# A change to a kernel

A Trainium2 kernel in raw Bass. Each change is traced through the code before it is run; then its result is given, and at the end why.

## The inputs

From the reference program:

~~~python
kernel_name = 'mk_vit_tower_cls_d4_tok_img768_r4_22caa5'
~~~

The reference program's inputs, by name, type and shape:

~~~text
x: float32 [64, 3, 84, 84]
cls_tok: float32 [1, 1, 192]
L0_tok_conv_w: float32 [192, 3, 16, 16]
L0_tok_conv_b: float32 [192]
L0_tok_pos_table: float32 [1024, 192]
L0_attn_qA: float32 [192, 48]
L0_attn_qB: float32 [48, 192]
L0_attn_kA: float32 [192, 48]
L0_attn_kB: float32 [48, 192]
L0_attn_vA: float32 [192, 48]
L0_attn_vB: float32 [48, 192]
L0_attn_o_w: float32 [192, 192]
L0_ffn_gate_w: float32 [192, 32]
L0_ffn_gate_b: float32 [32]
L0_ffn_w1: float32 [32, 192, 768]
L0_ffn_b1: float32 [32, 768]
L0_ffn_w2: float32 [32, 768, 192]
L0_ffn_b2: float32 [32, 192]
L1_attn_qkv_w: float32 [2304, 192]
L1_attn_proj_w: float32 [192, 768]
L1_attn_proj_b: float32 [192]
L1_attn_tab_kv: float32 [30, 64]
L1_attn_tab_kh: float32 [30, 64]
L1_attn_tab_vv: float32 [30, 64]
L1_attn_tab_vh: float32 [30, 64]
L1_ffn_Wg: float32 [192, 8]
L1_ffn_W1: float32 [8, 192, 768]
L1_ffn_b1: float32 [8, 768]
L1_ffn_W2: float32 [8, 768, 192]
L1_ffn_b2: float32 [8, 192]
L2_attn_qkv_w: float32 [576, 192]
L2_attn_proj_w: float32 [192, 192]
L2_attn_proj_b: float32 [192]
L2_attn_rand_matrix: float32 [12, 16, 32]
L2_ffn_ln1_g: float32 [192]
L2_ffn_ln1_b: float32 [192]
L2_ffn_in_w: float32 [576, 192]
L2_ffn_in_b: float32 [576]
L2_ffn_out_w: float32 [192, 192]
L2_ffn_out_b: float32 [192]
L2_ffn_mlp_w1: float32 [192, 768]
L2_ffn_mlp_b1: float32 [768]
L2_ffn_mlp_w2: float32 [768, 192]
L2_ffn_mlp_b2: float32 [192]
L2_ffn_ln2_g: float32 [192]
L2_ffn_ln2_b: float32 [192]
L2_ffn_gate_w: float32 [4, 192]
L2_ffn_gate_b: float32 [4]
L2_ffn_exp_w1: float32 [4, 192, 768]
L2_ffn_exp_b1: float32 [4, 768]
L2_ffn_exp_w2: float32 [4, 768, 192]
L2_ffn_exp_b2: float32 [4, 192]
L3_attn_Wq: float32 [192, 192]
L3_attn_bq: float32 [192]
L3_attn_Wk: float32 [192, 192]
L3_attn_bk: float32 [192]
L3_attn_Wv: float32 [192, 192]
L3_attn_bv: float32 [192]
L3_attn_Wo: float32 [192, 192]
L3_attn_bo: float32 [192]
L3_ffn_g1: float32 [192]
L3_ffn_b1: float32 [192]
L3_ffn_g2: float32 [192]
L3_ffn_b2: float32 [192]
L3_ffn_Wr: float32 [192]
L3_ffn_br: float32 []
L3_ffn_Wq: float32 [192, 192]
L3_ffn_bq: float32 [192]
L3_ffn_Wk: float32 [192, 192]
L3_ffn_bk: float32 [192]
L3_ffn_Wv: float32 [192, 192]
L3_ffn_bv: float32 [192]
L3_ffn_Wo: float32 [192, 192]
L3_ffn_bo: float32 [192]
L3_ffn_Wm: float32 [192, 192]
L3_ffn_bm: float32 [192]
L3_ffn_W1: float32 [192, 768]
L3_ffn_bf1: float32 [768]
L3_ffn_W2: float32 [768, 192]
L3_ffn_bf2: float32 [192]
~~~

## The kernel

This version passes the check below. Parts that the changes do not touch are left out, as marked.

~~~python
import numpy as np
import concourse.bass as bass
from concourse import mybir
from contextlib import ExitStack
F32 = mybir.dt.float32
F32R = mybir.dt.float32r
I32 = mybir.dt.int32
ALU = mybir.AluOpType
ACT = mybir.ActivationFunctionType
AX = mybir.AxisListType
D = 192
DA = 128
DB = D - DA
IMG, SLOT = 64, 26
SIDE = 5
TOK = IMG * SLOT
TILES = TOK // 128
HID = 768
HC = HID // 128
PIX = 768
# ... lines 21 to 26 stand in the diff
class Signal:
    def __init__(self, sem, at):
        self.sem, self.at = sem, at
class Attention:
    def __init__(self, dram, kind, H, d, G, qk, qcol, vcol, C, dve_steps, scale=1.0, bias=None, vb=None, ob=None,
                 no=2, R=96, NC=2, low_rank=False, mix=False):
        self.dram, self.kind, self.H, self.d, self.G = dram, kind, H, d, G
        self.qk, self.qcol, self.vcol, self.C, self.dve_steps = qk, qcol, vcol, C, dve_steps
        self.scale, self.bias, self.vb, self.ob, self.no = scale, bias, vb, ob, no
        self.no_q = 4 if kind == "performer" else NC
        self.R, self.NC, self.HCH, self.low_rank, self.mix = R, NC, H // NC, low_rank, mix
class Columns:
    def __init__(self, spec):
        self.at, self.n = {}, 0
        for name, width in spec:
            self.at[name] = (self.n, width)
            self.n += width
    def __getitem__(self, name):
        a, w = self.at[name]
        return slice(a, a + w)
    def lo(self, name):
# ... lines 48 to 54 stand in the diff
                     ("ln_L2f1", 4), ("ln_L2f2", 4), ("ln_L3f1", 4), ("ln_L3f2", 4),
                     ("L0_g", 64), ("L1_g", 16), ("L2_g", 8), ("L3_r", 4),
                     ("L0_b2", D), ("L1_b2", D), ("L2e_b2", D),
                     ("rand", 2 * D), ("tabk", 40), ("tabv", 64)])
ROW_COLS = Columns([("ones", 128), ("L0_gb", 32), ("L1_gb", 8), ("L2_gb", 4),
                    ("L3_br", 2), ("L2m_b2", D), ("L3_b2", D),
                    ("L3_bo", D), ("L3_bm", D)])
def vit_tower(nc, a, out, stop=99):
    ctx = ExitStack()
    def sb(name, shape, dt=F32, scope=None):
        return (scope or ctx).enter_context(nc.sbuf_tensor(name, shape, dt))
    def pb(name):
        return ctx.enter_context(nc.psum_tensor(name, [128, 512], F32))
    signals = {}
    def signal(name, start=START):
        signals[name] = Signal(ctx.enter_context(nc.semaphore(name)), start)
        return signals[name]
    with ctx:
        h_tok = sb("h_tok", [128, TILES, D])
        y_tok = sb("y_tok", [128, TILES, D])
        n_tok = sb("n_tok", [128, TILES, D])
# ... lines 76 to 80 left out
        shp = sb("shp", [128, SHAPE_COLS.n])
        dat = sb("dat", [128, DATA_COLS.n])
        row = sb("row", [1, ROW_COLS.n])
        gate = sb("gate", [128, TILES, 32])
        gate_t = feat[0:32, 1, :]
        gsc = feat[:, 0, :].rearrange("p (k n) -> p k n", k=4)
# ... lines 87 to 89 left out
        sml = sb("sml", [128, 160])
# ... lines 91 to 98 left out
        w2 = [sb(f"w2_{j}", [128, HC, 2 * D], F32R, ex) for j in range(2)]
# ... lines 100 to 118 left out
        at = ExitStack()
# ... lines 120 to 133 left out
        p_t = [sb(f"p_t{j}", [128, 12, 32], scope=at) for j in range(2)]
        p_x = [sb(f"p_x{j}", [128, 12, 32], scope=at) for j in range(2)]
        o_f = sb("o_f", [128, 2 * 6 * 208], scope=at)
        m12 = sb("m12", [128, 4, 12], scope=at)
        rel = [sb(f"rel{j}", [128, 12, 20], scope=at) for j in range(2)]
        bits = sb("bits", [128, 12, SLOT], scope=at)
# ... lines 140 to 145 stand in the diff
                 "w_in0", "w_in1", "w_split", "h_full", "h_act", "h_split", "y_full", "y_used", "att_in",
                 "job_full", "job_used", "staged", "bd_zero", "bd_full", "bd_low", "qk_ready", "s_full", "s_used", "z_full", "p_full",
# ... lines 148 to 153 stand in the diff
        def base(**adds):
            b = {k: signals[k].at for k in adds}
            for k, v in adds.items():
                signals[k].at += v
            return b
        def hold(eng):
            eng.sem_inc(s["holds"].sem, 1)
        def chain(eng, sig, n):
            def link(ins):
                ins.then_inc(sig.sem, 1)
                n[0] += 1
                eng.wait_ge(sig.sem, n[0])
            return link
# ... lines 167 to 175 left out
        def preload(func):
            c = 156 + (ACT.Sqrt, ACT.Exp).index(func) if func in (ACT.Sqrt, ACT.Exp) else 158
            nc.scalar.activation(sml[:, c:c + 1], shp[:, 0:1], func)
        def bc(ap, shape):
            return ap.to_broadcast(shape)
        def conv_phase():
            b = base(job_full=TILES, job_used=TILES)
            def tensor(pe):
# ... lines 184 to 188 left out
                def bias(t):
                    nc.tensor.matmul(bank[t % 8][:, 0:D], conv_row[0:1, 128 * t:128 * t + 128],
                                     conv_row[0:1, TOK:TOK + D], start=False, stop=True)\
                        .then_inc(s["job_full"].sem, 1)
# ... lines 193 to 203 left out
            def vector(dve):
                dve.wait_ge(s["consts_in"].sem, 16 * CONSTS)
                for t in range(TILES):
                    dve.wait_ge(s["job_full"].sem, b["job_full"] + t + 1)
                    nc.vector.tensor_tensor(h_tok[:, t, :], bank[t % 8][:, 0:D], tok0[:, t, :],
                                            ALU.add).then_inc(s["job_used"].sem, 1)
            phases.append(dict(tensor=tensor, vector=vector))
        def norm_phase(src, dst, *others):
            b = base(dve_step=2 * TILES + 2, act_step=1, scale_full=1)
            ON_DVE = 7
            def vector(dve):
# ... lines 215 to 220 left out
                nc.vector.tensor_scalar(rstd[:, 0, :], mv[:, :, 1], LN_EPS, None,
                                        ALU.add).then_inc(s["dve_step"].sem, 1)
# ... lines 223 to 225 left out
                nc.vector.scalar_tensor_tensor(rstd[:, 3, :], mv[:, :, 0], -1.0, rstd[:, 2, :], ALU.mult,
                                               ALU.mult).then_inc(s["scale_full"].sem, 1)
# ... lines 228 to 230 left out
            def scalar(act):
                preload(ACT.Sqrt)
                act.wait_ge(s["dve_step"].sem, b["dve_step"] + 2 * TILES + 1)
                nc.scalar.activation(rstd[:, 1, :], rstd[:, 0, :], ACT.Sqrt).then_inc(s["act_step"].sem, 1)
                act.wait_ge(s["scale_full"].sem, b["scale_full"] + 1)
                for t in range(ON_DVE, TILES):
                    nc.scalar.activation(dst[:, t, :], src[:, t, :], ACT.Identity, bias=rstd[:, 3, t:t + 1],
                                         scale=rstd[:, 2, t:t + 1])
            phases.append(beside(dict(vector=vector, scalar=scalar), *others))
        def transpose_b(o, x):
            ident = shp[:, SHAPE_COLS["ident"]]
            nc.tensor.transpose(o, x[:, DB:D], ident)
            return nc.tensor.transpose(o[0:DB, :], x[:, DA:D], ident)
        TBLK = [(0, 2), (2, 4), (6, 4), (10, 3)]
        def features_phase(src, *others, ln=None, norm_of=None):
            b = base(t_full=4, t_used=4, dve_step=2 * TILES + 4, root=4, normed=4, hi_full=4, scale_full=4, lo_full=4, hi_step=8 if ln else 0)
            ident = shp[:, SHAPE_COLS["ident"]]
            def banks(i, n):
                return bank[2 * i][:, 0:128 * n], bank[2 * i + 1][:, 0:128 * n]
            def tensor(pe):
                for i, (t0, n) in enumerate(TBLK):
                    if norm_of is not None:
                        pe.wait_ge(s["normed"].sem, b["normed"] + i + 1)
                    pa, pbk = banks(i, n)
                    for j in range(n):
                        y = src[:, t0 + j, :]
                        nc.tensor.transpose(pa[:, 128 * j:128 * j + 128], y[:, 0:DA], ident)
                        ins = transpose_b(pbk[:, 128 * j:128 * j + 128], y)
                    ins.then_inc(s["t_full"].sem, 1)
            def scalar(act):
                def root(i):
                    t0, n = TBLK[i]
# ... lines 263 to 265 left out
                def normalise(i):
                    t0, n = TBLK[i]
                    act.wait_ge(s["scale_full"].sem, b["scale_full"] + i + 1)
                    for t in range(t0, t0 + n):
                        ins = nc.scalar.activation(src[:, t, :], norm_of[:, t, :], ACT.Identity,
                                                   bias=rstd[:, 3, t:t + 1], scale=rstd[:, 2, t:t + 1])
                    ins.then_inc(s["normed"].sem, 1)
                def high(i):
                    t0, n = TBLK[i]
                    act.wait_ge(s["t_full"].sem, b["t_full"] + i + 1)
# ... lines 276 to 301 left out
            def vector(dve):
                def statistics(i):
                    t0, n = TBLK[i]
# ... lines 305 to 313 left out
                def scales(i):
                    t0, n = TBLK[i]
# ... lines 316 to 353 left out
        def gates(E, g_col, gb_col, kind):
            steps = {"softmax": 8, "top1": 12, "top2": 24}[kind]
# ... lines 356 to 367 left out
                        .then_inc(s["job_full"].sem, 1)
# ... lines 369 to 375 left out
                        ins = nc.tensor.matmul(o, row[0:1, ROW_COLS["ones"]], row[0:1, ROW_COLS[gb_col]],
                                               start=False, stop=True)
                ins.then_inc(s["job_full"].sem, 1)
            def turn(pe):
                pe.wait_ge(s["job_full"].sem, b["job_full"] + 6)
                for t in range(TILES):
                    if t >= 3:
                        pe.wait_ge(s["t_used"].sem, b["t_used"] + t - 2)
                    nc.tensor.transpose(bank[1 + t % 3][0:E, 0:128], gate[:, t, 0:E],
                                        shp[:, SHAPE_COLS["ident"]]).then_inc(s["t_full"].sem, 1)
                pe.wait_ge(s["t_used"].sem, b["t_used"] + TILES)
# ... lines 387 to 389 left out
                    act.wait_ge(s["job_full"].sem, b["job_full"] + j + 1)
# ... lines 391 to 399 left out
                    act.wait_ge(s["t_full"].sem, b["t_full"] + t + 1)
                    nc.scalar.activation(gate_t[0:E, 128 * t:128 * t + 128], bank[1 + t % 3][0:E, 0:128],
                                         ACT.Identity).then_inc(s["t_used"].sem, 1)
            def vector(dve):
# ... lines 404 to 408 left out
                dve.wait_ge(s["job_full"].sem, b["job_full"] + 5)
# ... lines 410 to 420 left out
                if kind != "top2":
# ... lines 422 to 425 left out
                    inv = bc(sml[:, 32:32 + TILES].unsqueeze(2), n3)
# ... lines 427 to 453 left out
                dve.sem_inc(s["job_full"].sem, 1)
            return dict(tensor=(logits, turn), scalar=(exponents, keep_turned), vector=vector)
        def expert_weights(E, dram, after):
            b = base(w_split=4 * E, w_in0=16 * ((E + 1) // 2), w_in1=16 * (E // 2))
            def sync(sp):
                sp.wait_ge(s[after[0]].sem, after[1])
                for e in range(min(E, 2)):
                    sp.dma_start(raw[e][:, :], dram[e]).then_inc((s["w_in0"], s["w_in1"])[e].sem, 16)
            def gpsimd(pool):
                split_weights(pool, b, 0, 0, 0)
            return dict(sync=sync), dict(gpsimd=gpsimd), b
# ... lines 465 to 480 left out
        def experts_phase(E, dram, b1_col, b2_col, res, func, weights, gating=None):
# ... lines 482 to 495 left out
            def sync(sp):
                if E > 2:
                    with sp.Fori(0, E // 2 - 1) as i:
                        for j in range(2):
                            sp.wait_ge(s["w_split"].sem, b["w_split"] + 4 * (2 * i + j + 1))
                            sp.dma_start(raw[j][:, :], dram[bass.ds(2 * i + j + 2, 1)]
                                         .rearrange("o p n -> p (o n)")).then_inc(w_in[j].sem, 16)
            def gpsimd(pool):
                def next_weights(e, j, i):
                    pool.wait_ge(s["h_split"].sem, b["h_split"] + 24 * e + 12)
                    def before_low():
                        pool.wait_ge(s["h_split"].sem, b["h_split"] + 24 * e + 24)
                        hold(pool)
                    split_weights(pool, b, e + 1, j, i, before_low)
                if E > 1:
                    next_weights(0, 1, 0)
                    with pool.Fori(0, E // 2 - 1) as i:
                        for j in range(2):
                            next_weights(2 * i + 1 + j, j, i + 1)
            def tensor(pe):
                if gating:
                    gating["tensor"][0](pe)
                def second_biases():
                    if gating:
                        gating["tensor"][1](pe)
                    for t in range(TILES):
# ... lines 522 to 527 left out
                        nc.tensor.matmul(bank[t % 4][:, 0:D], l, r, start=True, stop=True)\
                            .then_inc(s["y_full"].sem, 1)
                def up(e, j, k):
                    t0, nt = BLOCKS[k]
                    c = slice(128 * t0, 128 * (t0 + nt))
                    for m in range(HC):
                        n = 24 * e + 6 * k + m
                        pe.wait_ge(s["h_act"].sem, b["h_act"] + n - 3)
                        o = bank[4 + (6 * k + m) % 4][:, 0:128 * nt]
                        mc = slice(128 * m, 128 * m + 128)
                        five(o, [w1_hi[j][:, 0, mc], w1_hi[j][:, 1, mc]],
                             [w1_lo[j][:, 0, mc], w1_lo[j][:, 1, mc]],
                             xa_hi[:, c], xa_lo[:, c], xb[:, c], True).then_inc(s["h_full"].sem, 1)
                def down(e, j, k):
                    t0, nt = BLOCKS[k]
                    for t in range(nt):
# ... lines 544 to 546 left out
                        pe.wait_ge(s["y_used"].sem, b["y_used"] + n - (3 if t0 + t else 0))
# ... lines 548 to 554 left out
                        ins.then_inc(s["y_full"].sem, 1)
# ... lines 556 to 565 left out
            def scalar(act):
# ... lines 567 to 569 left out
                def body(e, j, i):
                    for k, (t0, nt) in enumerate(BLOCKS):
                        for m in range(HC):
# ... lines 573 to 575 left out
                            col = DATA_COLS.lo(b1_col) + m
                            hold(act)
                            bias = dat[:, col:col + 1] if E == 1 else dat[:, bass.ds(HC * e + col, 1)]
                            nc.scalar.activation(hid[(6 * k + m) % 3][:, 0:128 * nt],
                                                 bank[4 + (6 * k + m) % 4][:, 0:128 * nt], func,
                                                 bias=bias).then_inc(s["h_act"].sem, 1)
# ... lines 582 to 584 left out
            def vector(dve):
                if gating:
                    gating["vector"](dve)
                def add_second_biases():
                    for t in range(TILES):
                        dve.wait_ge(s["y_full"].sem, b["y_full"] + t + 1)
                        nc.vector.tensor_tensor(res[:, t, :], bank[t % 4][:, 0:D], res[:, t, :],
                                                ALU.add).then_inc(s["y_used"].sem, 1)
                def split(e, j, k):
                    t0, nt = BLOCKS[k]
# ... lines 595 to 597 left out
                    if not (is_first(e) and k == 0):
                        dve.wait_ge(s["y_full"].sem, b["y_full"] + prev)
                    for m in range(HC):
# ... lines 601 to 606 left out
                        nc.vector.tensor_tensor(hid_lo[k % 2][:, m, 0:w], h,
                                                hid_hi[k % 2][:, m, 0:w].bitcast(F32),
                                                ALU.subtract).then_inc(s["h_split"].sem, 1)
                def gather(e, j, k):
                    t0, nt = BLOCKS[k]
                    for t in range(t0, t0 + nt):
                        n = TILES * (e + 1) + t
                        dve.wait_ge(s["y_full"].sem, b["y_full"] + n + 1)
                        o = bank[t % 4]
                        g = 1.0 if E == 1 else gate[:, t, bass.ds(e, 1)]
                        nc.vector.scalar_tensor_tensor(res[:, t, :], o[:, 0:D], g, res[:, t, :], ALU.mult,
                                                       ALU.add).then_inc(s["dve_step"].sem, 1)
                        done_splits = 6 * min(k + 2, 4)
                        dve.wait_ge(s["dve_step"].sem, b["dve_step"] + STEPS * e + done_splits + t + 1)
                        nc.vector.scalar_tensor_tensor(res[:, t, :], o[:, D:2 * D], g, res[:, t, :], ALU.mult,
                                                       ALU.add).then_inc(s["y_used"].sem, 1)
                def body(e, j, i):
                    split(e, j, 0)
                    if is_first(e):
                        add_second_biases()
                    for k in range(1, 4):
                        split(e, j, k)
# ... lines 629 to 634 stand in the diff
            v = x[:, :, :].rearrange("p t d -> p (t d)")
            q = y_tok[:, :, :].rearrange("p t d -> p (t d)")
            top, one, sc, inv = (sml[:, 150 + j:151 + j] for j in range(4))
            def tensor(pe):
                pe.wait_ge(s["dve_step"].sem, b["dve_step"] + 1)
                nc.tensor.transpose(bank[0][0:1, 0:128], top, shp[:, SHAPE_COLS["ident"]])\
                    .then_inc(s["t_full"].sem, 1)
                pe.wait_ge(s["dve_step"].sem, b["dve_step"] + 4)
                nc.tensor.matmul(bank[1][:, 0:1], row[0:1, ROW_COLS["ones"]], one[0:1, :], start=True, stop=True)\
                    .then_inc(s["job_full"].sem, 1)
# ... lines 645 to 647 left out
                dve.wait_ge(s["t_full"].sem, b["t_full"] + 1)
# ... lines 649 to 651 left out
                dve.wait_ge(s["job_full"].sem, b["job_full"] + 1)
# ... lines 653 to 661 left out
        def route_phase():
            KEEP = max(1, int(round(0.15 * SLOT)))
            b = base(dve_step=9 + 4 * 2 + 4 * 4, job_full=4 + 12, job_used=4 + 12, bridge=112)
            turn_d = nc.dram_tensor("turn", (3, TOK), F32).ap()
# ... lines 666 to 674 left out
            def sync(sp):
                sp.wait_ge(s["phase_done"].sem, 3 * ROUTE[0])
                sp.dma_start(k_x[0:IMG, 1800:1800 + SLOT * SLOT], a["earlier"]).then_inc(s["bridge"].sem, 16)
                sp.wait_ge(s["job_used"].sem, b["job_used"] + 4)
                sp.dma_start(turn_d[0:1, :], s_row).then_inc(s["bridge"].sem, 16)
                sp.wait_ge(s["bridge"].sem, b["bridge"] + 32)
                sp.dma_start(s26, by_image(0)).then_inc(s["bridge"].sem, 16)
                sp.wait_ge(s["dve_step"].sem, b["dve_step"] + 9)
                sp.dma_start(by_image(1), w26).then_inc(s["bridge"].sem, 16)
                sp.dma_start(by_image(2), m26).then_inc(s["bridge"].sem, 16)
                sp.wait_ge(s["bridge"].sem, b["bridge"] + 80)
                sp.dma_start(w_row, turn_d[1:2, :]).then_inc(s["bridge"].sem, 16)
                sp.dma_start(m_row, turn_d[2:3, :]).then_inc(s["bridge"].sem, 16)
# ... lines 688 to 693 left out
                        .then_inc(s["job_full"].sem, 1)
# ... lines 695 to 699 left out
                    nc.tensor.matmul(bank[4 + x % 4][:, 0:NJ], row[0:1, ROW_COLS["ones"]],
                                     src[:, NJ * j:NJ * (j + 1)], start=True, stop=True).then_inc(s["job_full"].sem, 1)
            def scalar(act):
                for j in range(4):
                    act.wait_ge(s["job_full"].sem, b["job_full"] + j + 1)
                    nc.scalar.activation(s_row[:, NJ * j:NJ * (j + 1)], bank[j][0:1, 0:NJ], ACT.Sigmoid,
                                         bias=row[0:1, ROW_COLS.lo("L3_br"):ROW_COLS.lo("L3_br") + 1])\
                        .then_inc(s["job_used"].sem, 1)
            def vector(dve):
# ... lines 709 to 731 left out
                for x in range(12):
                    r, j = BROADCAST[x]
                    dve.wait_ge(s["job_full"].sem, b["job_full"] + 4 + x + 1)
# ... lines 735 to 737 left out
                    if r == 0:
                        nc.vector.tensor_tensor(o_f[:, 0:NJ], feat[:, 0, c], p, ALU.mult)
                        link(nc.vector.tensor_tensor(o_f[:, NJ:2 * NJ], feat[:, 1, c], p, ALU.mult))
                        nc.vector.tensor_reduce(pool[:, :, mc], o_f[:, 0:2 * NJ].rearrange(
                            "p (c m t) -> p c m t", c=2, t=SLOT), AX.X, ALU.add).then_inc(s["job_used"].sem, 1)
# ... lines 743 to 772 left out
            def vector(dve):
                nc.vector.tensor_tensor(dst[:, :, :], dst[:, :, :], src[:, :, :], ALU.add)
# ... lines 775 to 783 left out
            def sync(sp):
                sp.wait_ge(s["phase_done"].sem, 3 * after)
                if low_rank:
                    sp.dma_start(low[:, :], a[cfg.dram + "_low"]).then_inc(s["att_in"].sem, 16)
                    sp.dma_start(wp_raw[:, 2 * cfg.C:cols], a[cfg.dram]).then_inc(s["att_in"].sem, 16)
                else:
                    sp.dma_start(wp_raw[:, 0:cols], a[cfg.dram]).then_inc(s["att_in"].sem, 16)
# ... lines 791 to 803 left out
                            .then_inc(s["job_full"].sem, 1)
            def scalar(act):
                for m in range(5 if low_rank else 0):
                    for k in range(2):
                        n = 2 * m + k
                        act.wait_ge(s["job_full"].sem, b["job_full"] + n + 1)
                        c = k * cfg.C + D * m
                        nc.scalar.activation(wp_raw[:, c:c + D], bank[n % 4][:, 0:D], ACT.Identity)\
                            .then_inc(s["job_used"].sem, 1)
                act.wait_ge(s["att_in"].sem, b["att_in"] + (32 if low_rank else 16))
                if low_rank:
                    act.wait_ge(s["job_used"].sem, b["job_used"] + 10)
                nc.scalar.activation(wp_hi[:, 0:cols], wp_raw[:, 0:cols], ACT.Identity)\
                    .then_inc(s["att_hi"].sem, 1)
            def gpsimd(pool):
                for m in pads[:-2] + pads[-1:]:
                    nc.gpsimd.memset(m.bitcast(F32) if m.dtype == F32R else m, 0.0)
                pool.wait_ge(s["att_hi"].sem, b["att_hi"] + 1)
                nc.gpsimd.tensor_tensor(wp_lo[:, 0:cols], wp_raw[:, 0:cols], wp_hi[:, 0:cols].bitcast(F32),
                                        ALU.subtract).then_inc(s["pool_step"].sem, 1)
                pool.wait_ge(s["pool_step"].sem, b["pool_step"] + 1)
                nc.gpsimd.memset(pads[-2], 0.0).then_inc(s["att_ready"].sem, 1)
            return dict(sync=sync, tensor=tensor, scalar=scalar, gpsimd=gpsimd)
        def attention(cfg, res, *others):
# ... lines 828 to 925 left out
                        pool.wait_ge(s["job_full"].sem, b["job_full"] + at["v", t - 2, halves - 1] + 1)
# ... lines 927 to 934 left out
                        pool.wait_ge(s["av_full"].sem, b["av_full"] + halves * (t - 1))
# ... lines 936 to 979 left out
                    ins.then_inc(s["job_full"].sem, 1)
# ... lines 981 to 987 left out
                    ins.then_inc(s["job_full"].sem, 1)
# ... lines 989 to 1015 left out
                        ins.then_inc(s["av_full"].sem, 1)
# ... lines 1017 to 1023 left out
                             xb[:, m], True).then_inc(s["job_full"].sem, 1)
# ... lines 1025 to 1035 left out
                                         start=False, stop=True).then_inc(s["job_full"].sem, 1)
# ... lines 1037 to 1042 left out
                             xs[:, 2, t % 2, :], False).then_inc(s["job_full"].sem, 1)
# ... lines 1044 to 1064 left out
                        ins.then_inc(s["job_full"].sem, 1)
# ... lines 1066 to 1073 left out
                        nc.tensor.transpose(o[:, 64:192], feat[:, 1, c], ident).then_inc(s["t_full"].sem, 1)
# ... lines 1075 to 1093 left out
            def scalar(act):
# ... lines 1095 to 1097 left out
                    act.wait_ge(s["job_full"].sem, b["job_full"] + at[name] + 1)
# ... lines 1099 to 1136 left out
                            act.wait_ge(s["av_full"].sem, b["av_full"] + halves * (t - 1))
# ... lines 1138 to 1152 left out
                        act.wait_ge(s["av_full"].sem, b["av_full"] + halves * (t - 1))
# ... lines 1154 to 1170 left out
                def values(i, g):
# ... lines 1172 to 1176 left out
                    for v in range(halves):
                        act.wait_ge(s["av_full"].sem, b["av_full"] + halves * t + v + 1)
                        src = bank[av_banks[(halves * t + v) % NA]][:, 0:104 * m].rearrange("p (c n) -> p c n", c=m)
                        dst = o4[:, v * m:v * m + m, g, :]
                        if cfg.vb:
                            for c in range(no):
                                col = DATA_COLS.lo(cfg.vb) + c
                                ins = nc.scalar.activation(dst[:, c], src[:, c], ACT.Identity,
                                                           bias=dat[:, col:col + 1])
# ... lines 1186 to 1188 left out
                def project_out(i):
                    for k in range(2):
                        o = job("out", i, k)[:, 0:n]
                        dst = feat[:, k, n * i:n * i + n]
                        if cfg.ob:
                            col = DATA_COLS.lo(cfg.ob) + k
# ... lines 1195 to 1218 left out
            def vector(dve):
# ... lines 1220 to 1224 left out
                def link(ins):
                    tick(ins)
                    dve.wait_ge(s["it_dve"].sem, done[0])
                def spread(i):
# ... lines 1229 to 1239 left out
                    for c in range(NC):
                        last = ("fk", i, c) if cfg.kind == "performer" else ("qk", i, qk.index(("k", c)))
# ... lines 1242 to 1252 left out
                def shift(t, g):
# ... lines 1254 to 1282 left out
                    if cfg.kind == "rel":
# ... lines 1284 to 1305 left out
                        nc.vector.tensor_tensor(z4, s4, rel_u[:, 0, :, :].unsqueeze(3).to_broadcast(g4),
                                                ALU.add).then_inc(s["s_used"].sem, 1)
# ... lines 1308 to 1329 left out
                            dve.wait_ge(s["job_full"].sem, b["job_full"] + at["mass", t - 1, 0] + 1)
# ... lines 1331 to 1375 left out
                def add_back(i, g):
                    for y in added_back(i, g):
                        dve.wait_ge(s["t_full"].sem, b["t_full"] + y + 1)
                        nc.vector.tensor_tensor(res[:, y, :], bank[back_banks[y % NB]][:, 0:D], res[:, y, :],
                                                ALU.add).then_inc(s["t_used"].sem, 1)
# ... lines 1381 to 1402 left out
        l1 = Attention("L1_att", "rel", 12, 64, 2, [(k, c) for k in ("q", "k") for c in range(6)],
                    lambda x: 128 * x, 12 * 128, 18 * 128, 65, scale=0.125, ob="L1_ob", no=6, R=128, NC=6)
        l2a = Attention("L2_att", "performer", dve_steps=17, ob="L2a_ob", NC=4, **std)
        l2f = Attention("L2_fat", "softmax", dve_steps=17, scale=0.25, bias="L2f", vb="L2f_vb", ob="L2f_ob", **std)
        l3a = Attention("L3_att", "log2", dve_steps=25, bias="L3a", vb="L3a_vb", ob="L3a_ob", **std)
        l3f = Attention("L3_fat", "softmax", dve_steps=19, scale=0.25, bias="L3f", vb="L3f_vb", ob="L3f_ob", mix=True,
# ... lines 1409 to 1414 stand in the diff
        attention(l0, h_tok, load)
        features_phase(n_tok, split, norm_of=h_tok)
# ... lines 1417 to 1427 stand in the diff
        features_phase(n_tok, ln="ln_L2f1", norm_of=y_tok)
        load, split, w = expert_weights(1, a["L2_mlp"], scores_done())
        attention(l2f, y_tok, load)
        features_phase(y_tok, split)
        experts_phase(1, a["L2_mlp"], "L2m_b1", "L2m_b2", y_tok, ACT.Gelu, w)
        load, split, w = expert_weights(4, a["L2_exp"], ("phase_done", 3 * len(phases)))
        features_phase(n_tok, load, split, ln="ln_L2f2", norm_of=y_tok)
# ... lines 1435 to 1442 left out
        features_phase(n_tok, ln="ln_L3f1", norm_of=y_tok)
# ... lines 1444 to 1446 left out
        load, split, w = expert_weights(1, a["L3_mlp"], scores_done())
        attention(l3f, y_tok, load)
        features_phase(n_tok, split, ln="ln_L3f2", norm_of=y_tok)
# ... lines 1450 to 1457 left out
        def run(eng, kind):
            for n, ph in enumerate(phases):
                if kind in ph:
                    ph[kind](eng)
                if kind != "gpsimd":
                    eng.drain().then_inc(s["phase_done"].sem, 1)
                eng.wait_ge(s["phase_done"].sem, 3 * (n + 1))
        @block.sync
        def _(sp):
            for dst, src in ((conv_w[:, :, :], a["conv_w"]), (conv_row[:, :], a["conv_row"])):
                sp.dma_start(dst, src).then_inc(s["conv_in"].sem, 16)
            for c in range(PIX // 128):
# ... lines 1470 to 1475 stand in the diff
            sp.wait_ge(s["phase_done"].sem, 3 * len(phases))
            sp.dma_start(out, h_tok[:, :, :]).then_inc(s["out_done"].sem, 16)
            sp.wait_ge(s["out_done"].sem, 16)
        @block.gpsimd
        def _(pool):
            for n in started:
                pool.sem_inc(signals[n].sem, START)
# ... lines 1483 to 1498 left out
def shape_pack():
# ... lines 1500 to 1505 left out
    inv = 1.0 / 10000.0 ** (np.arange(0, 32, 2, dtype=np.float32) / 32)
# ... lines 1507 to 1526 left out
def expert_pack(w1, w2):
    E = w1.shape[0]
    o = np.zeros((E, 128, RAW), w1.dtype)
    v = o[:, :, :2 * HID].reshape(E, 128, 2, HID)
    v[:, :, 0] = w1[:, :DA]
    v[:, :DB, 1] = w1[:, DA:]
    v[:, DB:, 1] = w1[:, DA:]
# ... lines 1534 to 1539 stand in the diff
    g = {k: np.asarray(v) for k, v in i.items()}
    f = np.float32
    dat = np.zeros((128, DATA_COLS.n), f)
    row = np.zeros((1, ROW_COLS.n), f)
# ... lines 1544 to 1550 stand in the diff
    for name, v in (("L2f_qb", g["L2_ffn_in_b"][:D]), ("L2f_kb", g["L2_ffn_in_b"][D:2 * D]),
                    ("L3a_qb", g["L3_attn_bq"]), ("L3a_kb", g["L3_attn_bk"]),
                    ("L3f_qb", g["L3_ffn_bq"]), ("L3f_kb", g["L3_ffn_bk"])):
        col(name, v.reshape(2, 96).T)
    for name, v in (("L2f_vb", g["L2_ffn_in_b"][2 * D:]), ("L3a_vb", g["L3_attn_bv"]), ("L3f_vb", g["L3_ffn_bv"])):
        col(name, pad2(v[:, None])[:, :, 0])
    for name, v in (("L1_ob", g["L1_attn_proj_b"]), ("L2a_ob", g["L2_attn_proj_b"]), ("L2f_ob", g["L2_ffn_out_b"]),
# ... lines 1558 to 1601 left out
    tok0[:, 0] = g["cls_tok"][0, 0]
    tok0[:, 1:] = pos
    arrays = {
        "conv_row": np.concatenate([(np.arange(TOK) % SLOT != 0).astype(f), g["L0_tok_conv_b"]])[None],
        "shape_pack": shape_pack(), "data_pack": dat, "row_pack": row,
        "pixels": px.reshape(PIX // 128, 128, TOK).transpose(1, 0, 2),
# ... lines 1608 to 1614 stand in the diff
    }
    def att(name, qkv, o):
        o = pad2(o).reshape(128, -1) if o.shape[0] == D else \
            o.reshape(-1, 128, D).transpose(1, 0, 2).reshape(128, -1)
        arrays[name] = np.concatenate([pad2(qkv).reshape(128, -1), o], 1) if qkv is not None else o
    def twice(m):
# ... lines 1621 to 1635 left out
    arrays["earlier"] = np.tile((t[None, :] < t[:, None]).astype(f).reshape(1, -1), (IMG, 1))
# ... lines 1637 to 1650 left out
~~~

## The check

Each version is built for the chip and then run in the instruction-level simulator with its race detector on. The run must end, and the outputs must be finite and agree with the reference within bounds. A version can fail by a data race, a semaphore race, a deadlock, NaN or inf, wrong values, a read of memory that it has not written, or a refusal by the build. The simulator fills memory that was never written with NaN and refuses most reads of bytes that still belong to an earlier tile.

## Change 1, to the kernel above

~~~diff
--- before.py
+++ after.py
@@ -21,6 +21,10 @@
 BLOCKS = [(0, 3), (3, 3), (6, 3), (9, 4)]
 RAW = 2 * HID + HC * D
 START = 64
+ROW = 200
+PLACES = (TOK + 8 * 127) // 128
+PACK = RAW + 8
+ROUTE_COLS_8 = 128 + 128 + 13 * 8 + 64 + PLACES * 8
 LN_EPS = 1e-5
 LOG2E = 1.4426950408889634
 BIG = 1.0e30
@@ -48,7 +52,7 @@
         return self.at[name][0]
 SHAPE_COLS = Columns([("ident", 128), ("head16", 6), ("head32", 3), ("head64", 2), ("cos", SLOT), ("sin", SLOT),
                       ("causal", SLOT), ("halfnorm", D), ("rowcol", 10), ("outside", 1), ("order8", 8)])
-DATA_COLS = Columns([("L0_b1", 32 * HC), ("L1_b1", 8 * HC), ("L2m_b1", HC), ("L2e_b1", 4 * HC), ("L3_b1", HC),
+DATA_COLS = Columns([("L0_b1", 32 * HC), ("L2m_b1", HC), ("L2e_b1", 4 * HC), ("L3_b1", HC),
                      ("L2f_qb", 2), ("L2f_kb", 2), ("L3a_qb", 2), ("L3a_kb", 2), ("L3f_qb", 2), ("L3f_kb", 2),
                      ("L2f_vb", 2), ("L3a_vb", 2), ("L3f_vb", 2),
                      ("L1_ob", 2), ("L2a_ob", 2), ("L2f_ob", 2), ("L3a_ob", 2), ("L3f_ob", 2),
@@ -140,6 +144,23 @@
         rel_u = sb("rel_u", [128, 2, 12, 5], scope=at)
         rel_a = sb("rel_a", [128, 12, 32], scope=at)
         at.close()
+        dp = ExitStack()
+        x_ext = sb("x_ext", [128, TILES, ROW], scope=dp)
+        rp = sb("rp", [128, ROUTE_COLS_8], scope=dp)
+        w_e = [sb(f"w_e{j}", [128, PACK], scope=dp) for j in range(3)]
+        x_in = [sb(f"x_in{j}", [128, ROW], scope=dp) for j in range(4)]
+        x_t = [sb(f"x_t{j}", [128, 256], scope=dp) for j in range(2)]
+        h_e = [sb(f"h_e{j}", [128, HC, 128], scope=dp) for j in range(2)]
+        y_e = [sb(f"y_e{j}", [128, D], scope=dp) for j in range(4)]
+        cum = [sb(f"cum{j}", [128, TILES, 8], scope=dp) for j in range(2)]
+        tot = sb("tot", [128, 8], scope=dp)
+        nbl = sb("nbl", [128, 3, 8], scope=dp)
+        wide = sb("wide", [128, 8 * PLACES], scope=dp)
+        slot_f = sb("slot_f", [128, TILES], scope=dp)
+        slot = sb("slot", [128, TILES], I32, dp)
+        place_f = sb("place_f", [1, PLACES], scope=dp)
+        place = sb("place", [1, PLACES], I32, dp)
+        dp.close()
         bank = [pb(f"bank{j}") for j in range(8)]
         pix_in = [ctx.enter_context(nc.semaphore(f"pix_in{c}")) for c in range(PIX // 128)]
         names = ["consts_in", "conv_in", "phase_done", "dve_step", "act_step", "pool_step",
@@ -148,6 +169,12 @@
                  "px_full", "av_full", "av_used", "t_full", "t_used", "out_done", "bridge", "k_done",
                  "o_split", "it_dve", "holds", "root", "normed", "hi_full", "scale_full", "lo_full", "hi_step", "rel_table", "att_hi", "att_ready"]
         s = {n: signal(n) for n in names}
+        route = {n: ctx.enter_context(nc.semaphore("route_" + n)) for n in
+                 ("rows_clear", "tables", "counted", "ranked", "slots", "places", "rows_out", "x_turned", "x_kept", "up_full",
+                  "hid_full", "y_full", "y_kept", "y_out", "b_full", "b_used", "step")}
+        w_e_in = [ctx.enter_context(nc.semaphore(f"w_e_in{j}")) for j in range(3)]
+        x_e_in = [ctx.enter_context(nc.semaphore(f"x_e_in{j}")) for j in range(4)]
+        y_tok_in = [ctx.enter_context(nc.semaphore(f"y_tok_in{j}")) for j in range(4)]
         s["consts_in"].at = s["w_in0"].at = s["w_in1"].at = s["att_in"].at = s["out_done"].at = s["bridge"].at = 0
         s["phase_done"].at = s["conv_in"].at = 0
         phases = []
@@ -629,6 +656,173 @@
                         gather(e, j, k - 1)
                     gather(e, j, 3)
                 over_experts(dve, body)
+            phases.append(dict(tensor=tensor, scalar=scalar, vector=vector, gpsimd=gpsimd, sync=sync))
+        def route_tables():
+            def sync(sp):
+                sp.dma_start(rp[:, :], a["route_tables"]).then_inc(route["tables"], 16)
+                sp.dma_start(x_ext[:, :, D:ROW], a["numbers"]).then_inc(route["tables"], 16)
+            return dict(sync=sync)
+        def routed_phase(pack, b2_col, res, gating):
+            E, N = 8, PLACES
+            tri, ones, = rp[:, 0:128], rp[:, 128:256]
+            upto = rp[:, 256:360].rearrange("p (e k) -> p e k", e=E)
+            before = rp[:, 360:424].rearrange("p (e f) -> p e f", e=E)
+            places = rp[0:1, 424:424 + E * N].rearrange("p (b e) -> p b e", e=E)
+            chosen = gsc[:, 2, 0:TILES * E]
+            c3 = chosen.rearrange("p (t e) -> p t e", e=E)
+            inv = sml[:, 32:32 + TILES]
+            rows_d, back_d = route_rows, route_back
+            def sync(sp):
+                sp.wait_ge(route["places"], 1)
+                for p in range(N):
+                    if p >= 3:
+                        sp.wait_ge(route["y_full"], p - 2)
+                    e = sp.value_load(place[0:1, p:p + 1], min_val=0, max_val=E - 1)
+                    sp.dma_start(w_e[p % 3][:, :], pack[bass.ds(e, 1)].rearrange("o p n -> p (o n)"))\
+                        .then_inc(w_e_in[p % 3], 16)
+                    if p == 0:
+                        sp.wait_ge(route["rows_out"], 16 * TILES)
+                    if p >= 4:
+                        sp.wait_ge(route["y_out"], 16 * (p - 3))
+                    sp.dma_start(x_in[p % 4][:, :], rows_d[128 * p:128 * p + 128, :]).then_inc(x_e_in[p % 4], 16)
+                sp.wait_ge(route["y_out"], 16 * N)
+                for q, (t0, nt) in enumerate(BLOCKS):
+                    sp.dma_start(y_tok[:, t0:t0 + nt, :], back_d[128 * t0:128 * (t0 + nt), :]
+                                 .rearrange("(t p) d -> p t d", p=128)).then_inc(y_tok_in[q], 16)
+            def gpsimd(pool):
+                pool.wait_ge(route["rows_clear"], 16)
+                pool.wait_ge(route["tables"], 32)
+                pool.wait_ge(route["slots"], 1)
+                for t in range(TILES):
+                    nc.gpsimd.indirect_dma_start(rows_d[:, :], bass.IndirectOffsetOnAxis(slot[:, t:t + 1], 0),
+                                                 x_ext[:, t, :], None).then_inc(route["rows_out"], 16)
+                for p in range(N):
+                    pool.wait_ge(route["y_kept"], p + 1)
+                    pool.wait_ge(x_e_in[p % 4], 16 * (p // 4 + 1))
+                    nc.gpsimd.indirect_dma_start(
+                        back_d[:, :], bass.IndirectOffsetOnAxis(x_in[p % 4][:, D:D + 1].bitcast(I32), 0),
+                        y_e[p % 4][:, :], None).then_inc(route["y_out"], 16)
+            def tensor(pe):
+                gating["tensor"][0](pe)
+                pe.wait_ge(route["tables"], 32)
+                pe.wait_ge(route["counted"], 1)
+                o = bank[0][:, 0:TILES * E]
+                last = cum[0]
+                nc.tensor.matmul(bank[1][:, 0:E], ones, last[:, TILES - 1, :], start=True, stop=True)
+                nc.tensor.matmul(o, tri, chosen, start=True, stop=False)
+                nc.tensor.matmul(o[:, E:], ones, last[:, 0:TILES - 1, :].rearrange("p t e -> p (t e)"),
+                                 start=False, stop=True).then_inc(route["ranked"], 1)
+                gating["tensor"][1](pe)
+                for t in range(TILES):
+                    if t >= 4:
+                        pe.wait_ge(route["b_used"], t - 3)
+                    nc.tensor.matmul(bank[4 + t % 4][:, 0:D], gate_t[0:E, 128 * t:128 * t + 128],
+                                     dat[0:E, DATA_COLS[b2_col]], start=True, stop=True).then_inc(route["b_full"], 1)
+                pe.wait_ge(route["b_used"], TILES)
+                def turn(p):
+                    pe.wait_ge(x_e_in[p % 4], 16 * (p // 4 + 1))
+                    if p >= 2:
+                        pe.wait_ge(route["x_kept"], p - 1)
+                    ident = shp[:, SHAPE_COLS["ident"]]
+                    nc.tensor.transpose(bank[6 + p % 2][:, 0:128], x_in[p % 4][:, 0:DA], ident)
+                    nc.tensor.transpose(bank[6 + p % 2][0:DB, 128:256], x_in[p % 4][:, DA:D], ident)\
+                        .then_inc(route["x_turned"], 1)
+                def up(p):
+                    pe.wait_ge(w_e_in[p % 3], 16 * (p // 3 + 1))
+                    pe.wait_ge(route["x_kept"], p + 1)
+                    w = w_e[p % 3]
+                    for m in range(HC):
+                        if p >= 2:
+                            pe.wait_ge(route["hid_full"], HC * (p - 2) + m + 1)
+                        o = bank[2 * (p % 2) + m // 4][:, 128 * (m % 4):128 * (m % 4) + 128]
+                        nc.tensor.matmul(o, w[:, 128 * m:128 * m + 128], x_t[p % 2][:, 0:128], start=True, stop=False)
+                        nc.tensor.matmul(o, w[0:DB, HID + 128 * m:HID + 128 * m + 128], x_t[p % 2][0:DB, 128:256],
+                                         start=False, stop=True).then_inc(route["up_full"], 1)
+                def down(p):
+                    if p >= 2:
+                        pe.wait_ge(route["y_kept"], p - 1)
+                    for m in range(HC):
+                        pe.wait_ge(route["hid_full"], HC * p + m + 1)
+                        ins = nc.tensor.matmul(bank[4 + p % 2][:, 0:D], h_e[p % 2][:, m, :],
+                                               w_e[p % 3][:, 2 * HID + D * m:2 * HID + D * m + D],
+                                               start=m == 0, stop=m == HC - 1)
+                    ins.then_inc(route["y_full"], 1)
+                turn(0)
+                up(0)
+                for p in range(1, N):
+                    turn(p)
+                    up(p)
+                    down(p - 1)
+                down(N - 1)
+            def scalar(act):
+                gating["scalar"][0](act)
+                gating["scalar"][1](act)
+                preload(ACT.Silu)
+                for p in range(N):
+                    for m in range(HC):
+                        act.wait_ge(route["up_full"], HC * p + m + 1)
+                        if p >= 2:
+                            act.wait_ge(route["y_full"], p - 1)
+                        o = bank[2 * (p % 2) + m // 4][:, 128 * (m % 4):128 * (m % 4) + 128]
+                        nc.scalar.activation(h_e[p % 2][:, m, :], o, ACT.Silu, bias=w_e[p % 3][:, RAW + m:RAW + m + 1])\
+                            .then_inc(route["hid_full"], 1)
+            def vector(dve):
+                gating["vector"](dve)
+                link = chain(dve, Signal(route["step"], 0), [0])
+                steps = ((c3, cum[1], 1), (cum[1], cum[0], 2), (cum[0], cum[1], 4), (cum[1], cum[0], 8))
+                for f, o, w in steps:
+                    nc.vector.tensor_copy(o[:, 0:w, :], f[:, 0:w, :])
+                    link(nc.vector.tensor_tensor(o[:, w:TILES, :], f[:, w:TILES, :], f[:, 0:TILES - w, :], ALU.add))
+                dve.sem_inc(route["counted"], 1)
+                dve.wait_ge(route["tables"], 32)
+                dve.wait_ge(route["ranked"], 1)
+                n8 = [128, E, TILES]
+                w8 = wide[:, 0:E * TILES].rearrange("p (e k) -> p e k", e=E)
+                link(nc.vector.tensor_copy(tot[:, :], bank[1][:, 0:E]))
+                link(nc.vector.tensor_tensor(w8, bc(tot[:, :].unsqueeze(2), n8), upto, ALU.is_gt))
+                link(nc.vector.tensor_reduce(nbl[:, 0, :], w8, AX.X, ALU.add))
+                w9 = wide[:, 0:E * E].rearrange("p (e f) -> p e f", e=E)
+                link(nc.vector.tensor_tensor(w9, nbl[:, 0, :].unsqueeze(1).to_broadcast([128, E, E]), before, ALU.mult))
+                link(nc.vector.tensor_reduce(nbl[:, 1, :], w9, AX.X, ALU.add))
+                w10 = wide[0:1, 0:E * N].rearrange("p (b e) -> p b e", e=E)
+                link(nc.vector.tensor_tensor(w10, nbl[0:1, 1, :].unsqueeze(1).to_broadcast([1, N, E]), places, ALU.is_le))
+                link(nc.vector.tensor_reduce(place_f[:, :], w10, AX.X, ALU.add))
+                link(nc.vector.tensor_scalar(place_f[:, :], place_f[:, :], float(E - 1), None, ALU.min))
+                nc.vector.tensor_copy(place[:, :], place_f[:, :]).then_inc(route["places"], 1)
+                link(nc.vector.tensor_tensor(nbl[:, 2, :], nbl[:, 1, :], nbl[:, 0, :], ALU.subtract))
+                w11 = wide[:, 0:TILES * E].rearrange("p (t e) -> p t e", e=E)
+                link(nc.vector.scalar_tensor_tensor(
+                    w11, nbl[:, 2, :].unsqueeze(1).to_broadcast([128, TILES, E]), 128.0,
+                    bank[0][:, 0:TILES * E].rearrange("p (t e) -> p t e", e=E), ALU.mult, ALU.add))
+                link(nc.vector.tensor_tensor(w11, w11, c3, ALU.mult))
+                link(nc.vector.tensor_reduce(slot_f[:, :], w11, AX.X, ALU.add))
+                nc.vector.tensor_copy(slot[:, :], slot_f[:, :]).then_inc(route["slots"], 1)
+                for t in range(TILES):
+                    dve.wait_ge(route["b_full"], t + 1)
+                    nc.vector.tensor_tensor(res[:, t, :], bank[4 + t % 4][:, 0:D], res[:, t, :], ALU.add)\
+                        .then_inc(route["b_used"], 1)
+                def keep_x(p):
+                    dve.wait_ge(route["x_turned"], p + 1)
+                    if p >= 2:
+                        dve.wait_ge(route["up_full"], HC * (p - 1))
+                    nc.vector.tensor_copy(x_t[p % 2][:, 0:128], bank[6 + p % 2][:, 0:128])
+                    nc.vector.tensor_copy(x_t[p % 2][0:DB, 128:256], bank[6 + p % 2][0:DB, 128:256])\
+                        .then_inc(route["x_kept"], 1)
+                def keep_y(p):
+                    dve.wait_ge(route["y_full"], p + 1)
+                    if p >= 4:
+                        dve.wait_ge(route["y_out"], 16 * (p - 3))
+                    nc.vector.tensor_copy(y_e[p % 4][:, :], bank[4 + p % 2][:, 0:D]).then_inc(route["y_kept"], 1)
+                keep_x(0)
+                for p in range(1, N):
+                    keep_x(p)
+                    keep_y(p - 1)
+                keep_y(N - 1)
+                for q, (t0, nt) in enumerate(BLOCKS):
+                    dve.wait_ge(y_tok_in[q], 16)
+                    for t in range(t0, t0 + nt):
+                        nc.vector.scalar_tensor_tensor(res[:, t, :], y_tok[:, t, :], inv[:, t:t + 1], res[:, t, :],
+                                                       ALU.mult, ALU.add)
             phases.append(dict(tensor=tensor, scalar=scalar, vector=vector, gpsimd=gpsimd, sync=sync))
         def quantise_phase(x):
             b = base(dve_step=10, t_full=1, job_full=1)
@@ -1409,6 +1603,8 @@
                      **std)
         def scores_done():
             return "s_full", signals["s_full"].at + 16
+        route_rows = nc.dram_tensor("route_rows", (128 * PLACES, ROW), F32).ap()
+        route_back = nc.dram_tensor("route_back", (TOK + 128 * PLACES, D), F32).ap()
         conv_phase()
         features_phase(n_tok, attention_weights(l0, 1), norm_of=h_tok)
         load, split, w = expert_weights(32, a["L0_exp"], scores_done())
@@ -1417,11 +1613,10 @@
         g = gates(32, "L0_g", "L0_gb", "softmax")
         experts_phase(32, a["L0_exp"], "L0_b1", "L0_b2", h_tok, ACT.Gelu, w, g)
         features_phase(n_tok, attention_weights(l1, len(phases)), norm_of=h_tok)
-        load, split, w = expert_weights(8, a["L1_exp"], ("av_full", signals["av_full"].at + 2 * 14))
-        attention(l1, h_tok, load)
-        features_phase(n_tok, split, norm_of=h_tok)
+        attention(l1, h_tok)
+        features_phase(x_ext[:, :, 0:D], dict(sync=lambda sp, n=len(phases): sp.wait_ge(s["phase_done"].sem, 3 * n)), route_tables(), norm_of=h_tok)
         g = gates(8, "L1_g", None, "top1")
-        experts_phase(8, a["L1_exp"], "L1_b1", "L1_b2", h_tok, ACT.Silu, w, g)
+        routed_phase(a["L1_exp"], "L1_b2", h_tok, g)
         features_phase(n_tok, attention_weights(l2a, len(phases)), norm_of=h_tok)
         attention(l2a, h_tok)
         norm_phase(h_tok, y_tok, attention_weights(l2f, len(phases)))
@@ -1470,6 +1665,7 @@
                 sp.dma_start(pix[:, c, :], a["pixels"][:, c, :]).then_inc(pix_in[c], 16)
             for dst, src in loads:
                 sp.dma_start(dst, src).then_inc(s["consts_in"].sem, 16)
+            sp.dma_start(route_rows, a["rows_clear"]).then_inc(route["rows_clear"], 16)
             for ph in phases:
                 if "sync" in ph:
                     ph["sync"](sp)
@@ -1534,6 +1730,30 @@
     o[:, :, :2 * HID] = v.reshape(E, 128, 2 * HID)
     o[:, :, 2 * HID:] = w2.reshape(E, HC, 128, D).transpose(0, 2, 1, 3).reshape(E, 128, HC * D)
     return o
+def routed_pack(w1, w2, b1):
+    E = w1.shape[0]
+    o = np.zeros((E, 128, PACK), w1.dtype)
+    o[:, :, :RAW] = expert_pack(w1, w2)
+    o[:, :, RAW:RAW + HC] = b1.reshape(E, HC, 128).transpose(0, 2, 1)
+    return o
+def route_tables_pack():
+    o = np.zeros((128, ROUTE_COLS_8), np.float32)
+    p = np.arange(128)
+    o[:, 0:128] = p[:, None] < p[None, :]
+    o[:, 128:256] = 1
+    o[:, 256:360] = np.tile(128.0 * np.arange(13), 8)[None]
+    e = np.arange(8)
+    o[:, 360:424] = (e[None, :] <= e[:, None]).reshape(1, -1)
+    o[:, 424:] = np.repeat(np.arange(PLACES), 8)[None]
+    return o
+def numbers_pack():
+    o = np.zeros((128, TILES, ROW - D), np.int32)
+    o[:, :, 0] = 128 * np.arange(TILES)[None] + np.arange(128)[:, None]
+    return o.view(np.float32)
+def clear_pack():
+    o = np.zeros((128 * PLACES, ROW), np.float32)
+    o[:, D] = (TOK + np.arange(128 * PLACES)).astype(np.int32).view(np.float32)
+    return o
 def chunked_bias(b):
     return b.reshape(-1, HC, 128).transpose(2, 0, 1).reshape(128, -1)
 def layout(i):
@@ -1544,7 +1764,6 @@
     def col(name, v):
         dat[:v.shape[0], DATA_COLS[name]] = v
     col("L0_b1", chunked_bias(g["L0_ffn_b1"]))
-    col("L1_b1", chunked_bias(g["L1_ffn_b1"]))
     col("L2m_b1", chunked_bias(g["L2_ffn_mlp_b1"]))
     col("L2e_b1", chunked_bias(g["L2_ffn_exp_b1"]))
     col("L3_b1", chunked_bias(g["L3_ffn_bf1"]))
@@ -1608,7 +1827,8 @@
         "conv_w": g["L0_tok_conv_w"].reshape(D, PIX).T.reshape(PIX // 128, 128, D).transpose(1, 0, 2),
         "tok0": tok0.reshape(TILES, 128, D).transpose(1, 0, 2),
         "L0_exp": expert_pack(g["L0_ffn_w1"], g["L0_ffn_w2"]),
-        "L1_exp": expert_pack(g["L1_ffn_W1"], g["L1_ffn_W2"]),
+        "L1_exp": routed_pack(g["L1_ffn_W1"], g["L1_ffn_W2"], g["L1_ffn_b1"]),
+        "route_tables": route_tables_pack(), "numbers": numbers_pack(), "rows_clear": clear_pack(),
         "L2_mlp": expert_pack(g["L2_ffn_mlp_w1"][None], g["L2_ffn_mlp_w2"][None]),
         "L2_exp": expert_pack(g["L2_ffn_exp_w1"], g["L2_ffn_exp_w2"]),
         "L3_mlp": expert_pack(g["L3_ffn_W1"][None], g["L3_ffn_W2"][None]),
~~~

### Trace

1. Hunks in order.
- Constants: `PLACES = (1664 + 1016)//128 = 20`, `ROW = 200`, `PACK = 2688 + 8 = 2696`, `ROUTE_COLS_8 = 128+128+104+64+160 = 584`.
- `DATA_COLS` loses `L1_b1` (48 columns).
- Scope `dp`: x_ext, rp, w_e×3, x_in×4, x_t, h_e, y_e, cum, tot, nbl, wide, slot, place, opened after `at.close()`.
- 17 `route_*` semaphores, plus w_e_in×3, x_e_in×4 and y_tok_in×4.
- `route_tables`: two loads. `routed_phase`: PE banks 0, 1, 4-7, then 0-5 for up/down, 6-7 for turns; new DVE, ACT, Pool and SP streams.
- DRAM `route_rows` (2560×200) and `route_back` (4224×192).
- Phase list: L1 expert preload and split removed, features now go to `x_ext`, `routed_phase` replaces `experts_phase`.
- One `rows_clear` DMA before the phases. Host packs for the new arrays.

2. Space and reuse. The large tiles are x_ext at 10400 bytes and w_e at 32352 bytes per partition, in a scope opened where `at` was closed. Could a load land on attention data still in use? The added lambda does `sp.wait_ge(s["phase_done"].sem, 3 * n)` with n bound at the call, after attention(l1) has been appended. SP therefore issues both table loads after that phase. The load of `a["numbers"]` writes `x_ext[:, :, D:ROW]`, while ScalarE writes columns 0:D; these are disjoint. Closed.

3. Removed preload. `expert_weights(8, ...)` advanced w_split, w_in0 and w_in1 through `base`, and its producers and consumers go together (load, split, experts_phase). The later `expert_weights(1, ...)` takes its base from the unadvanced `.at`. The counts stay aligned.

4. Host tables. rp 256:360 holds 128·k for k=0..12, repeated 8 times, and is read as (e k). Columns 360:424 hold f<=e, and 424:584 holds the place number b repeated 8 times. `nbl[0]` counts k with tot > 128k, which is ceil(tot/128). `nbl[1]` is the inclusive prefix. `places` compares prefix <= b, giving the expert of block b, capped at 7. The shapes agree: w8 is 8×13, w9 is 8×8, w10 is 20×8 = 160 = the width of `wide`. The most blocks needed is 20, so slots stay below 2560.

5. The scan. w=1: chosen to cum[1]. w=2: to cum[0]. w=4: to cum[1]. w=8: to cum[0]. The last step covers 13 tiles. Each `tensor_copy` is unlinked, but the `tensor_tensor` after it is linked and waited for, with the copy ahead of it. The Trainium skill's page on VectorE describes that queue as strict FIFO and says a semaphore wait removes the stale same-engine read. `dve.sem_inc(route["counted"], 1)` follows the last link wait, so PE reads a finished cum[0].

6. PE ranks. After `counted`, PE issues the totals matmul into `bank[1][:, 0:E]`, then the tri matmul into `bank[0][:, 0:104]` (start), then an accumulation into columns 8:104, which increments `ranked`. tri[k,i] = k<i gives the exclusive rank inside a tile, and the second matmul adds earlier tiles. The group on bank 0 has one start and matching later columns; the start on bank 1 is in another bank. The values are right at this point.

7. The next PE instructions. Directly after `.then_inc(route["ranked"], 1)` comes `gating["tensor"][1](pe)`, which is `turn`:
- `pe.wait_ge(s["job_full"].sem, b["job_full"] + 6)`
- at t=0, no `t_used` wait because of `if t >= 3`
- `nc.tensor.transpose(bank[1 + t % 3][0:E, 0:128], gate[:, t, 0:E], ...)`, so t=0 writes bank 1, partitions 0:8, columns 0:128.

On DVE the totals are read by `link(nc.vector.tensor_copy(tot[:, :], bank[1][:, 0:E]))`, issued after `dve.wait_ge(route["ranked"], 1)`. The bytes at partitions 0:8, columns 0:8 of bank 1 are common to both.

8. Does anything hold the transpose until that copy is done? One candidate is the job_full wait. Its closing increment is `dve.sem_inc(s["job_full"].sem, 1)`, the last line of the gating vector function, and `routed_phase.vector` calls that function before the scan. `counted`, which PE has already waited for, is incremented later on DVE, so the +6 wait is already met when PE reaches it. Other candidates are `t_used`, waited on only from t=3 and incremented by ScalarE's `keep_turned`, and `b_used`, which comes after `turn`. None of the waits ahead of the transpose depends on the copy. In the other direction, DVE waits only for `tables` and `ranked`, and `ranked` comes from a matmul before the transpose. The two are unordered.

9. Schedule. PE needs one satisfied wait after the rank matmul before it writes bank 1. DVE starts its read of bank 1 once `ranked` arrives. So both run in the same short interval, on the same bank and on quadrant 0. The Trainium skill's PSUM page says a TensorE write and a VectorE read on one bank × quadrant at the same time raise a collision and that readers can get wrong data. If the transpose lands first, `tot` on partitions 0:8 holds turned gate values. `place` is computed from partition 0, so the expert choice would also be spoiled. Either order leaves a write unordered with a read.

10. In the old path, `turn` followed logits with no other reader of bank 1 outstanding; the new totals read creates the hazard. Bank 0 differs. DVE reads it later for w11, and PE next writes it in `up(0)`, after `pe.wait_ge(route["b_used"], TILES)`, whose increments follow the w11 read on DVE. That one closes.

11. Remaining pipeline. Biases use banks 4..7, with b_used t-3 guarding each reuse at t=4. `turn(p)` uses bank 6+p%2: for p=2 it waits x_kept >= 1, so bank 6 has been read. `keep_x(2)` waits up_full >= 6, so x_t[0] is free. `up(2)` waits hid_full m+1, so its bank column has been read, though up writes can share a bank with ScalarE reads of other columns. At p=2, m=0, PE writes bank 0 with only hid_full >= 1 required, while ScalarE may still read bank 0 for p=0, m=1. By that time `down(0)` has been issued after `up(1)` and waited for hid_full >= 6, so all of block 0 has been read. Closed for that pair.

12. Within one block: `up(p)` m=1 writes bank 2(p%2), columns 128:256, while ScalarE may read m=0 from the same bank after up_full = 6p+1. No wait separates them, so this is a second possible bank conflict, at different columns. It comes later than step 8.

13. Shared DMA semaphores. `y_out` is waited for at 16(p-3) while up to three newer scatters may be in flight. The Trainium skill's DMA page warns that such a wait can be filled by a later DMA's early increments. This is possible, and also later than step 8.

14. Weighing. Tables, slot arithmetic, phase counts and bank 0 hold. The first fault met is the bank 1 pair: PE's t=0 transpose against DVE's copy into `tot`, overlapping bytes with no ordering on any schedule. Steps 12 and 13 rank below it. The forecast is a data race reported at bank 1.

Verdict before the run: it fails with a data race (chance of passing: 5 in 100).

### Result

The version failed with a data race.

~~~text
PsumBankConflict: PSUM bank conflict (core 0): DVE READ(bank1) and the earlier PE WRITE(bank1) both use PSUM bank 1, partitions 0-31, and nothing orders them: the earlier instruction is PE instruction #11786 and engine DVE is only synchronized with PE instructions through #11785.
Prior Instruction I-18153 :  PE Matmult wait:S[job_full]>=331 out=[dt.float32@bank1_set:[[512, 8], [1, 128]]] in=[dt.float32@shp_set:[[428, 128], [1, 128]], dt.float32@gate_set:[[416, 128], [1, 8]]] start_tensor_calc=True stop_tensor_calc=True is_transpose=True tile_size=(128, 32) tile_position=(0, 0)  update:S[t_full]++1
Current Instruction I-9411 : DVE TensorCopy wait:S[route_ranked]>=1 out=[dt.float32@tot_set:[[8, 128], [1, 8]]] in=[dt.float32@bank1_set:[[512, 128], [1, 8]]]  update:S[route_step]++1
~~~

## Trying a fix

Steps 7 and 8 found it: PE #11786, the `gate` transpose waiting for `job_full` >= 331, is unordered with DVE's copy of bank1 into `tot`. `turn` must wait for that copy, the fifth `route_step` increment. Steps 12 and 13 name sibling slips in `up_full` and `y_out`, mended too.

~~~diff
--- before.py
+++ after.py
@@ -172,5 +172,6 @@
         route = {n: ctx.enter_context(nc.semaphore("route_" + n)) for n in
                  ("rows_clear", "tables", "counted", "ranked", "slots", "places", "rows_out", "x_turned", "x_kept", "up_full",
-                  "hid_full", "y_full", "y_kept", "y_out", "b_full", "b_used", "step")}
+                  "hid_full", "y_full", "y_kept", "b_full", "b_used", "step")}
+        y_e_out = [ctx.enter_context(nc.semaphore(f"y_e_out{j}")) for j in range(4)]
         w_e_in = [ctx.enter_context(nc.semaphore(f"w_e_in{j}")) for j in range(3)]
         x_e_in = [ctx.enter_context(nc.semaphore(f"x_e_in{j}")) for j in range(4)]
@@ -684,7 +685,8 @@
                         sp.wait_ge(route["rows_out"], 16 * TILES)
                     if p >= 4:
-                        sp.wait_ge(route["y_out"], 16 * (p - 3))
+                        sp.wait_ge(y_e_out[p % 4], 16 * (p // 4))
                     sp.dma_start(x_in[p % 4][:, :], rows_d[128 * p:128 * p + 128, :]).then_inc(x_e_in[p % 4], 16)
-                sp.wait_ge(route["y_out"], 16 * N)
+                for j in range(4):
+                    sp.wait_ge(y_e_out[j], 16 * (N // 4))
                 for q, (t0, nt) in enumerate(BLOCKS):
                     sp.dma_start(y_tok[:, t0:t0 + nt, :], back_d[128 * t0:128 * (t0 + nt), :]
@@ -702,5 +704,5 @@
                     nc.gpsimd.indirect_dma_start(
                         back_d[:, :], bass.IndirectOffsetOnAxis(x_in[p % 4][:, D:D + 1].bitcast(I32), 0),
-                        y_e[p % 4][:, :], None).then_inc(route["y_out"], 16)
+                        y_e[p % 4][:, :], None).then_inc(y_e_out[p % 4], 16)
             def tensor(pe):
                 gating["tensor"][0](pe)
@@ -713,4 +715,5 @@
                 nc.tensor.matmul(o[:, E:], ones, last[:, 0:TILES - 1, :].rearrange("p t e -> p (t e)"),
                                  start=False, stop=True).then_inc(route["ranked"], 1)
+                pe.wait_ge(route["step"], 5)
                 gating["tensor"][1](pe)
                 for t in range(TILES):
@@ -761,5 +764,5 @@
                 for p in range(N):
                     for m in range(HC):
-                        act.wait_ge(route["up_full"], HC * p + m + 1)
+                        act.wait_ge(route["up_full"], HC * p + (4 if m < 4 else HC))
                         if p >= 2:
                             act.wait_ge(route["y_full"], p - 1)
@@ -812,5 +815,5 @@
                     dve.wait_ge(route["y_full"], p + 1)
                     if p >= 4:
-                        dve.wait_ge(route["y_out"], 16 * (p - 3))
+                        dve.wait_ge(y_e_out[p % 4], 16 * (p // 4))
                     nc.vector.tensor_copy(y_e[p % 4][:, :], bank[4 + p % 2][:, 0:D]).then_inc(route["y_kept"], 1)
                 keep_x(0)
~~~

Four scan links plus the `tot` copy make `route_step` 5, so the transpose follows the read. ScalarE starts on a bank only after its last `up` write, and `down(p - 2)` already precedes the bank's reuse. Four `y_e_out` semaphores count 5 scatters each, 20 in all. Three more semaphores are needed. The indirect scatters into `route_rows` and `route_back`, unordered among themselves, remain the main doubt if they are judged by whole tensor. Chance of passing: 69 in 100.

The patched version passed the check.

The patched version passed, though it was not run on a chip. `pe.wait_ge(route["step"], 5)` cures the bank 1 race; the overlap of `turn` with the `tot` copy is given up. So is ScalarE's early start on a half-written `up` bank. The run accepted the unordered scatters that the forecast doubted. The `up_full` and `y_e_out` hunks were not tested alone, and this run does not show whether the check needs them. Placing the totals in free columns of bank 0 should also serve, since PE next writes that bank in `up(0)`, after `b_used`.

## Why change 1 failed

The rule comes from the message and the PSUM page: two engines on one bank and quadrant must be ordered. A wait gives that order only if the increment it counts follows the read. Before the change no totals were read from bank 1, so `turn` had no such reader to wait for.

By the PSUM page a chip could be harmed too, if the two accesses overlap or the transpose lands first: a collision error, wrong data read, or totals overwritten (not run).

The trace in hindsight. The forecast was right, by the right cause. Steps 7 and 8 decided it, and the message confirms the pair.

Step 5 is false in "page on VectorE describes that queue as strict FIFO": the PSUM and TensorE pages state that; the VectorE page states the cure by semaphore.

Step 10's claim about the old path rests on left-out lines. The hazards of steps 12 and 13 were not reported by any run.

To carry over. When a new PSUM result is read by another engine and a reused helper follows on PE, list the banks the helper writes and check that, before its first write to the bank being read, some wait depends on that read; a wait met by an earlier increment does not order a later read.
